# A change to a kernel

A Trainium2 kernel in Tile for eight cores. Each change is traced through the code before it is run; then its result is given, and at the end why.

## The inputs

From the reference program:

~~~python
kernel_name = 'mk_xattn_seq_d1_seqx_r4_669047'
~~~

The reference program's inputs, by name, type and shape, before any split over the cores:

~~~text
x: bfloat16 [32, 256, 320]
ctx_2048: bfloat16 [32, 120, 512]
fside_S_0: bfloat16 [256]
L0_xattn_W_q: bfloat16 [320, 320]
L0_xattn_W_k: bfloat16 [512, 320]
L0_xattn_W_v: bfloat16 [512, 320]
L0_xattn_W_k_ip: bfloat16 [512, 320]
L0_xattn_W_v_ip: bfloat16 [512, 320]
L0_xattn_W_out: bfloat16 [320, 320]
L0_xattn_b_out: bfloat16 [320]
~~~

## The kernel

This version passes the check below.

~~~python
import numpy as np
import concourse.bass as bass
from concourse import mybir
from concourse.kernels.custom_comms.operand import get_peer_info
from concourse.libnrt import PhysicalAddress, logical_to_physical_core_id
AF = mybir.ActivationFunctionType
ALU = mybir.AluOpType
AX = mybir.AxisListType
BF = mybir.dt.bfloat16
F32 = mybir.dt.float32
NB, S, C, T, TX, E, H = 4, 256, 320, 120, 116, 512, 20
def input_shard_spec():
    c = ("core_a", "core_b", "hbm")
    return {"x": (c, None, None), "ctx_2048": (c, None, None)}
def _const_tables():
    p = np.arange(128)
    tab = np.zeros((128, 34), np.float32)
    for hl in range(8):
        tab[:, hl * 4 : 4 + hl * 4] = (p // 16 == hl)[:, None]
    tab[:, 32] = (p % 32) < 16
    tab[:, 33] = (p % 32) >= 16
    return tab
def kernel(tc, ins, outs):
    nc = tc.nc
    x, ctx, fs = ins["x"], ins["ctx_2048"], ins["fside_S_0"]
    wq, wk, wv = ins["L0_xattn_W_q"], ins["L0_xattn_W_k"], ins["L0_xattn_W_v"]
    wki, wvi = ins["L0_xattn_W_k_ip"], ins["L0_xattn_W_v_ip"]
    wo, bo = ins["L0_xattn_W_out"], ins["L0_xattn_b_out"]
    out = outs[0]
    tab_d = nc.inline_tensor(_const_tables(), name="tab")
    ET = mybir.EngineType
    LO, HI = float(2.0**-60), float(2.0**60)
    LS = float(2.0**8)
    with (
        tc.sbuf_pool(name="const", bufs=1) as cp,
        tc.sbuf_pool(name="pp", bufs=12) as ppool,
        tc.sbuf_pool(name="small", bufs=2) as sm,
        tc.psum_pool(name="psS", bufs=2) as psS,
        tc.psum_pool(name="psU", bufs=2) as psU,
        tc.psum_pool(name="psW", bufs=2) as psW,
    ):
        tab = cp.tile([128, 34], F32, name="tabs")
        hm = tab[:, 0:32]
        idn = cp.tile([128, 128], BF, name="idn")
        ones = cp.tile([128, 128], BF, name="ones")
        xs = cp.tile([128, 8, 384], BF, name="xs")
        ctxs = cp.tile([128, NB, E], BF, name="ctxs")
        Wq = cp.tile([128, 3, 384], BF, name="Wq")
        Wk = cp.tile([128, 4, 384], BF, name="Wk")
        Wv = cp.tile([128, 4, C], BF, name="Wv")
        Wki = cp.tile([128, 4, 384], BF, name="Wki")
        Wvi = cp.tile([128, 4, 384], BF, name="Wvi")
        Wo = cp.tile([128, 3, C], BF, name="Wo")
        Wpc = cp.tile([128, NB, C], BF, name="Wpc")
        bob = cp.tile([128, C], BF, name="bob")
        msk = cp.tile([128, 2], BF, name="msk")
        xT = cp.tile([128, NB, 3, S], BF, name="xT")
        qT = cp.tile([128, NB, 3, S], BF, name="qT")
        ctxT = cp.tile([128, NB, 4, T], BF, name="ctxT")
        kE = cp.tile([128, NB, 3, TX], BF, name="kE")
        kO = cp.tile([128, NB, 3, TX], BF, name="kO")
        G = cp.tile([128, NB, T], BF, name="G")
        V = cp.tile([128, NB, H, 21], BF, name="V")
        rnip = cp.tile([128, 16], F32, name="rnip")
        ipx = cp.tile([16, E], BF, name="ipx")
        ipT = cp.tile([128, 4, 16], BF, name="ipT")
        kipb = cp.tile([128, 3, NB, 32], BF, name="kipb")
        vipb = cp.tile([128, 3, NB, 80], BF, name="vipb")
        aip = cp.tile([128, NB, 2, 80], F32, name="aip")
        comb = [cp.tile([128, 2, 512], BF, name=f"comb{i}") for i in range(2)]
        res = cp.tile([128, 8, C], BF, name="res")
        gath = cp.tile([128, NB, 7, 2 * C], BF, name="gath")
        lnb = cp.tile([128, 1], F32, name="lnb")
        lnb2 = cp.tile([128, 1], F32, name="lnb2")
        rmx = cp.tile([128, 2, 2, H], F32, name="rmx")
        rmn = cp.tile([128, 2, 2, H], F32, name="rmn")
        good = cp.tile([128, 4 * H], BF, name="good")
        goodb = cp.tile([128, 4 * H], BF, name="goodb")
        flag = cp.tile([1, 1], F32, name="flag")
        flags = cp.tile([1, 8], F32, name="flags")
        fsum = cp.tile([1, 1], F32, name="fsum")
        fint = cp.tile([1, 1], mybir.dt.int32, name="fint")
        res2 = cp.tile([128, 8, C], BF, name="res2")
        gath2 = cp.tile([128, 7, 8 * C], BF, name="gath2")
        def kview(w):
            return w[:, :].rearrange("(k p) c -> p k c", p=128)
        def load_x(b, eng):
            eng.dma_start(
                out=xs[:, 2 * b : 2 * b + 2, 0:C],
                in_=x[b].rearrange("(st p) c -> p st c", p=128),
            )
        nc.scalar.dma_start(out=ctxs[0:T, 0, :], in_=ctx[0])
        load_x(0, nc.sync)
        nc.scalar.dma_start(out=Wk[:, :, 0:C], in_=kview(wk))
        nc.sync.dma_start(out=Wq[:, 0:2, 0:C], in_=kview(wq[0:256, :]))
        nc.sync.dma_start(out=Wq[0:64, 2, 0:C], in_=wq[256:320, :])
        nc.sync.dma_start(out=tab[:], in_=tab_d[:, :])
        nc.scalar.preload_act_table_set("natural_log_exp_and_others")
        warm = cp.tile([128, 512], BF, name="warm")
        nc.vector.memset(warm[:], 0.0)
        nc.gpsimd.memset(idn[:], 0.0)
        nc.gpsimd.affine_select(
            out=idn[:],
            in_=idn[:],
            compare_op=ALU.not_equal,
            fill=1.0,
            base=0,
            pattern=[[-1, 128]],
            channel_multiplier=1,
        )
        nc.vector.memset(xs[:, 0:2, C:384], 0.0)
        nc.vector.memset(Wk[:, :, C:384], 0.0)
        nc.gpsimd.memset(Wq[:, :, C:384], 0.0)
        nc.gpsimd.memset(Wq[64:128, 2, :], 0.0)
        nc.gpsimd.memset(xs[:, 2:8, C:384], 0.0)
        for b in range(NB):
            nc.sync.dma_start(out=ipx[4 * b : 4 * b + 4, :], in_=ctx[b, TX:T, :])
        nc.sync.dma_start(out=Wki[:, :, 0:C], in_=kview(wki))
        nc.sync.dma_start(out=Wvi[:, :, 0:C], in_=kview(wvi))
        nc.sync.dma_start(out=Wv[:], in_=kview(wv))
        nc.sync.dma_start(out=ctxs[0:T, 1, :], in_=ctx[1])
        load_x(1, nc.sync)
        nc.sync.dma_start(out=Wo[:, 0:2, :], in_=kview(wo[0:256, :]))
        nc.sync.dma_start(out=Wo[0:64, 2, :], in_=wo[256:320, :])
        nc.sync.dma_start(out=msk[:], in_=fs[:].rearrange("(st p) -> p st", p=128))
        for b in range(NB):
            nc.sync.dma_start(out=Wpc[80:81, b, :], in_=bo[:].unsqueeze(0))
        for b in (2, 3):
            nc.sync.dma_start(out=ctxs[0:T, b, :], in_=ctx[b])
            load_x(b, nc.sync)
        nc.gpsimd.memset(ones[:], 1.0)
        nc.gpsimd.memset(lnb[:], float(np.log(0.5)))
        nc.gpsimd.memset(lnb2[:], float(0.5 * np.log(LS)))
        nc.gpsimd.memset(Wki[:, :, C:384], 0.0)
        nc.gpsimd.memset(Wvi[:, :, C:384], 0.0)
        nc.gpsimd.memset(rmx[:], 1.0)
        nc.gpsimd.memset(rmn[:], 1.0)
        nc.gpsimd.memset(vipb[:], 0.0)
        nc.gpsimd.memset(V[:, :, :, 16:17], 1.0)
        for cb in comb:
            nc.gpsimd.memset(cb[:, :, 320:384], 0.0)
            nc.gpsimd.memset(cb[:, :, 464:465], 1.0)
        def wtile(shape, dt, name):
            return psW.tile(shape, dt, name=name, tag="W")
        def prep_ctxT(b):
            ct = wtile([128, 4, 128], BF, "ct")
            for k in range(4):
                nc.tensor.transpose(
                    ct[:, k, 0:T], ctxs[0:T, b, k * 128 : (k + 1) * 128], idn[0:T, 0:T]
                )
            yield
            nc.scalar.copy(ctxT[:, b, :, :], ct[:, :, 0:T])
        def prep_xT(b):
            xt = wtile([128, 3, S], BF, "xt")
            for k in range(3):
                for st in range(2):
                    nc.tensor.transpose(
                        xt[:, k, st * 128 : (st + 1) * 128],
                        xs[:, 2 * b + st, k * 128 : (k + 1) * 128],
                        idn[:],
                    )
            yield
            nc.vector.tensor_copy(xT[:, b, :, :], xt[:])
        def prep_q(b, js, eng="act"):
            qp = wtile([128, 2, S], F32, "qp")
            for i, j in enumerate(js):
                for k in range(3):
                    nc.tensor.matmul(
                        qp[:, i, :],
                        lhsT=Wq[:, k, j * 128 : (j + 1) * 128],
                        rhs=xT[:, b, k, :],
                        start=k == 0,
                        stop=k == 2,
                    )
            yield
            dst = qT[:, b, js[0] : js[-1] + 1, :]
            if eng == "act":
                nc.scalar.mul(dst, qp[:, 0 : len(js), :], 0.25)
            else:
                nc.vector.tensor_scalar(dst, qp[:, 0 : len(js), :], 0.25, None, op0=ALU.mult)
        def prep_kG(b, js=(0, 1, 2), withG=True, split=False):
            kp = wtile([128, 4, 128], F32, "kp")
            n = len(js)
            for i, j in enumerate(js):
                for k in range(4):
                    nc.tensor.matmul(
                        kp[:, i, 0:T],
                        lhsT=Wk[:, k, j * 128 : (j + 1) * 128],
                        rhs=ctxT[:, b, k, :],
                        start=k == 0,
                        stop=k == 3,
                    )
            if withG:
                for k in range(4):
                    nc.tensor.matmul(
                        kp[0:T, 3, 0:T],
                        lhsT=ctxT[:, b, k, :],
                        rhs=ctxT[:, b, k, :],
                        start=k == 0,
                        stop=k == 3,
                    )
            yield
            sj = slice(js[0], js[-1] + 1)
            nc.scalar.mul(kE[:, b, sj, :], kp[:, 0:n, 0:TX], tab[:, 32:33])
            if split:
                nc.vector.tensor_scalar(
                    kO[:, b, sj, :], kp[:, 0:n, 0:TX], tab[:, 33:34], None, op0=ALU.mult
                )
            else:
                nc.scalar.mul(kO[:, b, sj, :], kp[:, 0:n, 0:TX], tab[:, 33:34])
            if withG:
                nc.scalar.copy(G[0:TX, b, :], kp[0:TX, 3, 0:T])
        def prep_vc(b):
            nc.gpsimd.tensor_tensor(
                V[0:TX, b, :, 17:21],
                G[0:TX, b, TX:T].unsqueeze(1).to_broadcast([TX, H, 4]),
                rnip[0:TX, 4 * b : 4 * b + 4].unsqueeze(1).to_broadcast([TX, H, 4]),
                op=ALU.mult,
            )
            yield
        def prep_v(b):
            vp = wtile([128, 512], F32, "vp")
            for k in range(4):
                nc.tensor.matmul(
                    vp[0:TX, 0:C],
                    lhsT=ctxT[:, b, k, 0:TX],
                    rhs=Wv[:, k, :],
                    start=k == 0,
                    stop=k == 3,
                )
            yield
            nc.scalar.copy(
                V[0:TX, b, :, 0:16], vp[0:TX, 0:C].rearrange("p (h d) -> p h d", d=16)
            )
        def prep_rnip():
            junk = sm.tile([16, E], BF, name="junk", bufs=1)
            n2 = sm.tile([16, 1], F32, name="n2", bufs=1)
            nc.scalar.activation(junk[:], ipx[:], AF.Square, accum_out=n2[:])
            nc.vector.tensor_scalar(n2[:], n2[:], 1e-24, float(2.0**24), op0=ALU.max, op1=ALU.mult)
            nc.scalar.activation(n2[:], n2[:], AF.Ln)
            rn = sm.tile([16, 1], F32, name="rn", bufs=1)
            nc.scalar.activation(rn[:], n2[:], AF.Exp, bias=lnb[0:16], scale=-0.5)
            dg = sm.tile([16, 16], F32, name="dg", bufs=1)
            nc.vector.tensor_scalar(
                dg[:], idn[0:16, 0:16], rn[:, 0:1], float(2.0**12), op0=ALU.mult, op1=ALU.mult
            )
            on32 = sm.tile([16, 128], F32, name="on32", bufs=1)
            nc.gpsimd.memset(on32[:], 1.0)
            rp = wtile([128, 512], F32, "rp")
            nc.tensor.matmul(rp[:, 0:16], lhsT=on32[:], rhs=dg[:], start=True, stop=True)
            yield
            nc.vector.tensor_copy(rnip[:], rp[:, 0:16])
        def prep_ipT():
            it = wtile([128, 4, 16], BF, "it")
            for k in range(4):
                nc.tensor.transpose(
                    it[:, k, :], ipx[:, k * 128 : (k + 1) * 128], idn[0:16, 0:16]
                )
            yield
            nc.vector.tensor_copy(ipT[:], it[:])
        def prep_ip(which):
            W = (Wki, Wvi)[which]
            ip = wtile([128, 512], F32, "ip")
            for j in range(3):
                for k in range(4):
                    nc.tensor.matmul(
                        ip[:, j * 16 : (j + 1) * 16],
                        lhsT=W[:, k, j * 128 : (j + 1) * 128],
                        rhs=ipT[:, k, :],
                        start=k == 0,
                        stop=k == 3,
                    )
            yield
            for j in range(3):
                nh = 8 if j < 2 else 4
                dst = (
                    kipb[:, j, :, 0 : 4 * nh]
                    if which == 0
                    else vipb[:, j, :, 32 * j : 32 * j + 4 * nh]
                )
                nc.vector.tensor_tensor(
                    dst.rearrange("p b (h n) -> p b h n", n=4),
                    ip[:, j * 16 : (j + 1) * 16]
                    .rearrange("p (b n) -> p b n", n=4)
                    .unsqueeze(2)
                    .to_broadcast([128, NB, nh, 4]),
                    hm[:, 0 : 4 * nh]
                    .rearrange("p (h n) -> p h n", n=4)
                    .unsqueeze(1)
                    .to_broadcast([128, NB, nh, 4]),
                    op=ALU.mult,
                )
        def prep_wa(b):
            wp = wtile([128, 512], F32, "wp")
            for j in range(3):
                kk = 128 if j < 2 else 64
                nc.tensor.matmul(
                    wp[0:80, 0:C],
                    lhsT=vipb[0:kk, j, b, :],
                    rhs=Wo[0:kk, j, :],
                    start=j == 0,
                    stop=j == 2,
                )
            for st in range(2):
                for j in range(3):
                    n = 32 if j < 2 else 16
                    o = C + st * 80 + j * 32
                    nc.tensor.matmul(
                        wp[:, o : o + n],
                        lhsT=qT[:, b, j, st * 128 : (st + 1) * 128],
                        rhs=kipb[:, j, b, 0:n],
                        start=True,
                        stop=True,
                    )
            yield
            nc.scalar.copy(Wpc[0:80, b, :], wp[0:80, 0:C])
            nc.scalar.copy(
                aip[:, b, :, :], wp[:, C : C + 160].rearrange("p (s f) -> p s f", s=2)
            )
        def heat(n):
            hp = psU.tile([128, 512], F32, name="hp", tag="U")
            for _ in range(n):
                nc.tensor.matmul(
                    hp[:], lhsT=warm[:, 0:128], rhs=warm[:], start=True, stop=True
                )
        Pt, Wt, St, Sp = {}, {}, {}, {}
        def unit_S(b, u):
            sp = psS.tile([128, 2, 2, S], F32, name="sp", tag="S")
            for pr in range(2):
                for i in range(2):
                    slot = 2 * u + i
                    j, rg = slot // 4, 32 * (slot % 4)
                    nc.tensor.matmul(
                        sp[0:TX, i, pr, :],
                        lhsT=(kE, kO)[pr][rg : rg + 32, b, j, :],
                        rhs=qT[rg : rg + 32, b, j, :],
                        start=True,
                        stop=True,
                    )
            Sp[b, u] = sp
        def unit_exp(b, u):
            P = ppool.tile([128, 4, S], BF, name="P")
            nc.scalar.activation(
                P[0:TX].rearrange("p (i r) s -> p i r s", r=2), Sp[b, u][0:TX], AF.Exp
            )
            Pt[b, u] = P
        def unit_U(b, u):
            P = Pt[b, u]
            W = ppool.tile([128, 4, S], BF, name="W")
            for i in range(2):
                up = psU.tile([128, 2, S], F32, name="up", tag="U")
                nc.tensor.matmul(
                    up[0:TX],
                    lhsT=G[0:TX, b, 0:TX],
                    rhs=P[0:TX, 2 * i : 2 * i + 2, :],
                    start=True,
                    stop=True,
                )
                nc.vector.tensor_tensor(
                    W[0:TX, 2 * i : 2 * i + 2, :],
                    up[0:TX],
                    P[0:TX, 2 * i : 2 * i + 2, :],
                    op=ALU.mult,
                )
            Wt[b, u] = W
        def new_stats(b):
            for nm, sh in (("l2", [128, 2, H]), ("lu", [128, 2, 2, H]), ("rq", [128, 2, H]),
                           ("g", [128, 2, H, 4]), ("gm", [128, 2, H]), ("es", [128, 2, H])):
                St[b, nm] = sm.tile(sh, F32, name=nm)
        def pv_mm(b, pv, st, hs):
            sl = slice(st * 128, (st + 1) * 128)
            for h in hs:
                nc.tensor.matmul(
                    pv[:, h * 22 : h * 22 + 21],
                    lhsT=Pt[b, h // 4][0:TX, h % 4, sl],
                    rhs=V[0:TX, b, h, :],
                    start=True,
                    stop=True,
                )
                nc.tensor.matmul(
                    pv[:, h * 22 + 21 : h * 22 + 22],
                    lhsT=Wt[b, h // 4][0:TX, h % 4, sl],
                    rhs=ones[0:TX, 0:1],
                    start=True,
                    stop=True,
                )
        def pv_evac(b, pvv, ss):
            n = ss.stop - ss.start
            l2, lu, rq, g = (St[b, nm] for nm in ("l2", "lu", "rq", "g"))
            l, qf = pvv[:, :, :, 16], pvv[:, :, :, 21]
            rl, uu = lu[:, 0, ss, :], lu[:, 1, ss, :]
            nc.scalar.activation(l2[:, ss, :], l, AF.Square, scale=1e-12)
            nc.vector.reciprocal(rl, l)
            nc.vector.tensor_tensor(uu, qf, l2[:, ss, :], op=ALU.max)
            nc.scalar.activation(rq[:, ss, :], uu, AF.Ln, scale=LS)
            nc.scalar.activation(rq[:, ss, :], rq[:, ss, :], AF.Exp, bias=lnb2[:], scale=-0.5)
            nc.vector.tensor_tensor(
                comb[b % 2][:, ss, 0:C].rearrange("p s (h d) -> p s h d", d=16),
                pvv[:, :, :, 0:16],
                rl.unsqueeze(3).to_broadcast([128, n, H, 16]),
                op=ALU.mult,
            )
            nc.vector.tensor_tensor(
                g[:, ss],
                pvv[:, :, :, 17:21],
                rq[:, ss, :].unsqueeze(3).to_broadcast([128, n, H, 4]),
                op=ALU.mult,
            )
        def fin_pv(b, st):
            if st == 0:
                new_stats(b)
            pv = wtile([128, 512], F32, "pv")
            pv_mm(b, pv, st, range(H))
            yield
            pv_evac(
                b,
                pv[:, 0:440].rearrange("p (s h e) -> p s h e", s=1, e=22),
                slice(st, st + 1),
            )
        def check_acc(b):
            lu = St[b, "lu"]
            nc.vector.tensor_tensor(rmx[:], rmx[:], lu[:], op=ALU.max)
            nc.vector.tensor_tensor(rmn[:], rmn[:], lu[:], op=ALU.min)
        def check_task(b):
            yield
            check_acc(b)
        def fin_ch1(b, eng):
            g, gm = St[b, "g"], St[b, "gm"]
            gf = g[:].rearrange("p s h n -> p s (h n)")
            eng.tensor_tensor(gf, gf, aip[:, b, :, :], op=ALU.add)
            yield
            nc.vector.tensor_reduce(gm[:], g[:], axis=AX.X, op=ALU.max)
            eng.tensor_tensor(
                g[:], g[:], gm[:].unsqueeze(3).to_broadcast([128, 2, H, 4]), op=ALU.subtract
            )
        def fin_ch2(b, eng):
            g, es = St[b, "g"], St[b, "es"]
            yield
            nc.scalar.activation(g[:], g[:], AF.Exp)
            nc.vector.tensor_reduce(es[:], g[:], axis=AX.X, op=ALU.add)
            nc.vector.reciprocal(es[:], es[:])
            eng.tensor_tensor(
                es[:], es[:], msk[:].unsqueeze(2).to_broadcast([128, 2, H]), op=ALU.mult
            )
            eng.tensor_tensor(
                comb[b % 2][:, :, 384:464].rearrange("p s (h n) -> p s h n", n=4),
                g[:],
                es[:].unsqueeze(3).to_broadcast([128, 2, H, 4]),
                op=ALU.mult,
            )
        def fin_tpA(b):
            cb = comb[b % 2]
            tp = wtile([128, 2, 3, 128], BF, "tpA")
            for st in range(2):
                for k in range(3):
                    nc.tensor.transpose(
                        tp[:, st, k, :], cb[:, st, k * 128 : (k + 1) * 128], idn[:]
                    )
            yield
            ts = sm.tile([128, 2, 3, 128], BF, name="tsA")
            nc.vector.tensor_copy(ts[:], tp[:])
            St[b, "tsA"] = ts
        def fin_tpB(b):
            cb = comb[b % 2]
            tp = wtile([128, 2, 128], BF, "tpB")
            for st in range(2):
                nc.tensor.transpose(tp[0:81, st, :], cb[:, st, 384:465], idn[:])
            yield
            ts = sm.tile([128, 2, 128], BF, name="tsB")
            nc.vector.tensor_copy(ts[0:81], tp[0:81])
            St[b, "tsB"] = ts
        def fp_res(b, st, fp):
            for k in range(3):
                n = min(128, C - k * 128)
                nc.tensor.matmul(
                    fp[:, k * 128 : k * 128 + n],
                    lhsT=xT[:, b, k, st * 128 : (st + 1) * 128],
                    rhs=idn[:, 0:n],
                    start=k == 0,
                    stop=False,
                )
        def fp_text(b, st, fp):
            for k in range(3):
                kk = 128 if k < 2 else 64
                nc.tensor.matmul(
                    fp[:, 0:C],
                    lhsT=St[b, "tsA"][0:kk, st, k, :],
                    rhs=Wo[0:kk, k, :],
                    start=False,
                    stop=False,
                )
        def fp_ip(b, st, fp):
            nc.tensor.matmul(
                fp[:, 0:C],
                lhsT=St[b, "tsB"][0:81, st, :],
                rhs=Wpc[0:81, b, :],
                start=False,
                stop=True,
            )
        def fin_fp(b, st, dst=None):
            dst = res if dst is None else dst
            fp = wtile([128, 512], F32, "fp")
            fp_res(b, st, fp)
            fp_text(b, st, fp)
            fp_ip(b, st, fp)
            yield
            nc.scalar.copy(dst[:, 2 * b + st, :], fp[:, 0:C])
        groups = [list(range(8))]
        def phys_of(arm, r):
            lg = arm.logical - arm.logical % 8 + r
            ph = logical_to_physical_core_id(lg, arm.node_id_4, trn_type="TRN2")
            return PhysicalAddress.from_phys(ph, node_id=arm.node_id_4)
        def exchange(cc, sem, slots, mine, store):
            for arm in tc.SwitchCoreId([ET.Pool, ET.SP], n=128):
                rank = arm.logical % 8
                root = phys_of(arm, 0)
                if rank == 0:
                    total = 0
                    for r in range(1, 8):
                        src = phys_of(arm, r)
                        total += bin(get_peer_info(src, root).peer_dma_mask).count("1")
                    cc.wait_entry_barrier(synchronizes=[slots])
                    cc.wait_inc(sem, total, acquire=[slots])
                    store()
                else:
                    peer = get_peer_info(arm.pa, root)
                    cc.remote_dma(
                        slots[:, rank - 1, :],
                        mine,
                        remote_sem=sem,
                        pid=peer.peer_pid,
                        routing_id=peer.peer_routing_id,
                        dma_engine_mask=peer.peer_dma_mask,
                    )
        def send(cc, b):
            def store():
                ob = out.rearrange("(r b) (st p) c -> b p r st c", b=NB, p=128)[b]
                nc.sync.dma_start(out=ob[:, 0], in_=res[:, 2 * b : 2 * b + 2, :])
                for r in range(1, 8):
                    nc.sync.dma_start(
                        out=ob[:, r],
                        in_=gath[:, b, r - 1, :].rearrange("p (st c) -> p st c", c=C),
                    )
            exchange(
                cc,
                cc.sems[b],
                gath[:, b],
                res[:, 2 * b : 2 * b + 2, :].rearrange("p s c -> p (s c)"),
                store,
            )
            yield
        def check_send(cc):
            nc.gpsimd.tensor_scalar(
                good[:], rmx[:].rearrange("p a s h -> p (a s h)"), HI, None, op0=ALU.is_le
            )
            nc.gpsimd.tensor_scalar(
                goodb[:], rmn[:].rearrange("p a s h -> p (a s h)"), LO, None, op0=ALU.is_ge
            )
            nc.gpsimd.tensor_tensor(good[:], good[:], goodb[:], op=ALU.mult)
            cq = wtile([128, 512], F32, "cq")
            nc.tensor.matmul(
                cq[0:1, 0 : 4 * H], lhsT=ones[:, 0:1], rhs=good[:], start=True, stop=True
            )
            nc.vector.tensor_reduce(flag[:], cq[0:1, 0 : 4 * H], axis=AX.X, op=ALU.add)
            cc.remote_dma_broadcast_einops(
                flags[:], flag[:], remote_sem=cc.sems[NB], repeat="R p f -> S p (R f)"
            )
        def check_recv(cc):
            cc.wait_inc(cc.sems[NB], 16, acquire=[flags[:]])
            nc.vector.tensor_reduce(fsum[:], flags[:], axis=AX.X, op=ALU.add)
            nc.vector.tensor_copy(fint[:], fsum[:])
        def run(t):
            for _ in t:
                pass
        def exact_P(b, u):
            P = ppool.tile([128, 4, S], BF, name="P")
            for st in range(2):
                sl = slice(st * 128, (st + 1) * 128)
                sp = psS.tile([128, 2, 512], F32, name="spx", tag="S")
                for i in range(2):
                    slot = 2 * u + i
                    j, rg = slot // 4, 32 * (slot % 4)
                    for pr in range(2):
                        nc.tensor.matmul(
                            sp[:, i, pr * TX : (pr + 1) * TX],
                            lhsT=qT[rg : rg + 32, b, j, sl],
                            rhs=(kE, kO)[pr][rg : rg + 32, b, j, :],
                            start=True,
                            stop=True,
                        )
                spv = sp[:, :, 0 : 2 * TX].rearrange("p i (r t) -> p i r t", t=TX)
                nm = sm.tile([128, 2, 2], F32, name="nm")
                nc.vector.tensor_reduce(nm[:], spv, axis=AX.X, op=ALU.max)
                nc.vector.tensor_scalar(nm[:], nm[:], -1.0, None, op0=ALU.mult)
                Px = sm.tile([128, 4, TX], BF, name="Px")
                for i in range(2):
                    for r in range(2):
                        nc.scalar.activation(
                            Px[:, 2 * i + r, :], spv[:, i, r, :], AF.Exp, bias=nm[:, i, r : r + 1]
                        )
                pt = wtile([128, 4, 128], BF, "pt")
                for h in range(4):
                    nc.tensor.transpose(pt[0:TX, h, :], Px[:, h, :], idn[:])
                nc.vector.tensor_copy(P[0:TX, :, sl], pt[0:TX])
            Pt[b, u] = P
        def exact_path(cc):
            for b in range(NB):
                for u in range(5):
                    exact_P(b, u)
                    unit_U(b, u)
                for t in (
                    fin_pv(b, 0),
                    fin_pv(b, 1),
                    fin_ch1(b, nc.vector),
                    fin_ch2(b, nc.vector),
                    fin_tpA(b),
                    fin_tpB(b),
                    fin_fp(b, 0, res2),
                    fin_fp(b, 1, res2),
                ):
                    run(t)
            def store():
                ob = out.rearrange("(r b) (st p) c -> p r (b st) c", b=NB, p=128)
                nc.sync.dma_start(out=ob[:, 0], in_=res2[:])
                for r in range(1, 8):
                    nc.sync.dma_start(
                        out=ob[:, r],
                        in_=gath2[:, r - 1, :].rearrange("p (q c) -> p q c", c=C),
                    )
            exchange(
                cc,
                cc.sems[NB + 1],
                gath2[:],
                res2[:].rearrange("p q c -> p (q c)"),
                store,
            )
        pre, post = {}, {}
        def add(n, t):
            post.setdefault(n, []).append(t)
        add(1, prep_rnip())
        add(1, prep_ipT())
        add(1, prep_vc(0))
        add(2, prep_ip(0))
        add(2, prep_v(0))
        add(3, prep_ip(1))
        add(4, prep_wa(0))
        for b in range(1, NB):
            n0 = 5 * (b - 1)
            add(n0, prep_ctxT(b))
            add(n0 + 1, prep_xT(b))
            add(n0 + 2, prep_kG(b))
            add(n0 + 2, prep_q(b, (0, 1)))
            add(n0 + 3, prep_vc(b))
            add(n0 + 3, prep_q(b, (2,)))
            add(n0 + 3, prep_v(b))
            add(n0 + 4, prep_wa(b))
        LAST = NB - 1
        with tc.collective(
            replica_groups=groups, shared_outs=[gath[:], gath2[:], flags[:]], sems=NB + 2
        ) as cc:
            for b in range(LAST):
                n0 = 5 * (b + 1)
                fast = b == LAST - 1
                eng = nc.vector if fast else nc.gpsimd
                add(n0, fin_pv(b, 0))
                add(n0 + (0 if fast else 1), fin_pv(b, 1))
                add(n0 + (1 if fast else 2), fin_ch1(b, eng))
                add(n0 + (1 if fast else 2), fin_tpA(b))
                add(n0 + (2 if fast else 3), fin_ch2(b, eng))
                add(n0 + (3 if fast else 4), check_task(b))
                add(n0 + (3 if fast else 4), fin_tpB(b))
                add(n0 + (3 if fast else 5), fin_fp(b, 0))
                add(n0 + (4 if fast else 6), fin_fp(b, 1))
                add(n0 + (4 if fast else 6), send(cc, b))
            with tc.manual_schedule(engines={ET.PE, ET.Activation, ET.DVE}):
                U = [(n // 5, n % 5) for n in range(5 * NB)]
                heat(7)
                run(prep_ctxT(0))
                run(prep_xT(0))
                heat(1)
                run(prep_kG(0, (0,), True, True))
                run(prep_q(0, (0,), "dve"))
                heat(1)
                unit_S(*U[0])
                unit_S(*U[1])
                unit_exp(*U[0])
                run(prep_kG(0, (1, 2), False))
                run(prep_q(0, (1, 2), "dve"))
                pv3 = None
                for n in range(5 * NB):
                    if n + 2 < 5 * NB:
                        unit_S(*U[n + 2])
                    if n + 1 < 5 * NB:
                        unit_exp(*U[n + 1])
                    unit_U(*U[n])
                    for t in post.get(n, []):
                        run(t)
                    if n >= 5 * NB - 2:
                        if pv3 is None:
                            new_stats(LAST)
                            pv3 = psS.tile([128, 2, 512], F32, name="pv3", tag="S")
                            hs = range(0, 12)
                        else:
                            hs = range(12, 16)
                        for st in range(2):
                            pv_mm(LAST, pv3[:, st, :], st, hs)
                fp3 = psS.tile([128, 2, 512], F32, name="fp3", tag="S")
                for st in range(2):
                    pv_mm(LAST, pv3[:, st, :], st, range(16, 20))
                for st in range(2):
                    fp_res(LAST, st, fp3[:, st, :])
                pv_evac(
                    LAST,
                    pv3[:, :, 0:440].rearrange("p s (h e) -> p s h e", e=22),
                    slice(0, 2),
                )
                run(fin_ch1(LAST, nc.vector))
                run(fin_tpA(LAST))
                run(fin_ch2(LAST, nc.vector))
                run(fin_tpB(LAST))
                check_acc(LAST)
                for st in range(2):
                    fp_text(LAST, st, fp3[:, st, :])
                for st in range(2):
                    fp_ip(LAST, st, fp3[:, st, :])
                nc.scalar.copy(res[:, 2 * LAST, :], fp3[:, 0, 0:C])
                nc.vector.tensor_copy(res[:, 2 * LAST + 1, :], fp3[:, 1, 0:C])
                run(send(cc, LAST))
                check_send(cc)
            check_recv(cc)
            v = nc.values_load(fint[0:1, 0:1])
            with tc.If(v < 8 * 128 * 4 * H):
                exact_path(cc)
~~~

## The check

Each version is built for the chip and then run in the instruction-level simulator with its race detector on. The run must end, and the outputs must be finite and agree with the reference within bounds. A version can fail by a data race, a semaphore race, a deadlock, NaN or inf, wrong values, a read of memory that it has not written, or a refusal by the build. The simulator fills memory that was never written with NaN and refuses most reads of bytes that still belong to an earlier tile. Tile gives a tile its slot at its first write; tiles of one tag take their slots in the order in which the code first writes them, while other ready work may be reordered; a deadlock over slots is found when the kernel is built.

## Change 1, to the kernel above

~~~diff
--- before.py
+++ after.py
@@ -80,7 +80,8 @@
         flags = cp.tile([1, 8], F32, name="flags")
         fsum = cp.tile([1, 1], F32, name="fsum")
         fint = cp.tile([1, 1], mybir.dt.int32, name="fint")
-        res2 = cp.tile([128, 8, C], BF, name="res2")
+        xsf = xs[:].rearrange("p q c -> p (q c)")[:, 0 : 8 * C]
+        res2 = xsf.rearrange("p (q c) -> p q c", c=C)
         gath2 = cp.tile([128, 7, 8 * C], BF, name="gath2")
         def kview(w):
             return w[:, :].rearrange("(k p) c -> p k c", p=128)
@@ -113,13 +114,13 @@
         nc.gpsimd.memset(Wq[:, :, C:384], 0.0)
         nc.gpsimd.memset(Wq[64:128, 2, :], 0.0)
         nc.gpsimd.memset(xs[:, 2:8, C:384], 0.0)
+        nc.sync.dma_start(out=ctxs[0:T, 1, :], in_=ctx[1])
+        load_x(1, nc.sync)
         for b in range(NB):
             nc.sync.dma_start(out=ipx[4 * b : 4 * b + 4, :], in_=ctx[b, TX:T, :])
         nc.sync.dma_start(out=Wki[:, :, 0:C], in_=kview(wki))
         nc.sync.dma_start(out=Wvi[:, :, 0:C], in_=kview(wvi))
         nc.sync.dma_start(out=Wv[:], in_=kview(wv))
-        nc.sync.dma_start(out=ctxs[0:T, 1, :], in_=ctx[1])
-        load_x(1, nc.sync)
         nc.sync.dma_start(out=Wo[:, 0:2, :], in_=kview(wo[0:256, :]))
         nc.sync.dma_start(out=Wo[0:64, 2, :], in_=wo[256:320, :])
         nc.sync.dma_start(out=msk[:], in_=fs[:].rearrange("(st p) -> p st", p=128))
@@ -139,6 +140,7 @@
         nc.gpsimd.memset(V[:, :, :, 16:17], 1.0)
         for cb in comb:
             nc.gpsimd.memset(cb[:, :, 320:384], 0.0)
+            nc.gpsimd.memset(cb[:, :, 465:512], 0.0)
             nc.gpsimd.memset(cb[:, :, 464:465], 1.0)
         def wtile(shape, dt, name):
             return psW.tile(shape, dt, name=name, tag="W")
@@ -246,6 +248,7 @@
             )
             on32 = sm.tile([16, 128], F32, name="on32", bufs=1)
             nc.gpsimd.memset(on32[:], 1.0)
+            yield
             rp = wtile([128, 512], F32, "rp")
             nc.tensor.matmul(rp[:, 0:16], lhsT=on32[:], rhs=dg[:], start=True, stop=True)
             yield
@@ -392,6 +395,7 @@
             nc.scalar.activation(l2[:, ss, :], l, AF.Square, scale=1e-12)
             nc.vector.reciprocal(rl, l)
             nc.vector.tensor_tensor(uu, qf, l2[:, ss, :], op=ALU.max)
+            yield
             nc.scalar.activation(rq[:, ss, :], uu, AF.Ln, scale=LS)
             nc.scalar.activation(rq[:, ss, :], rq[:, ss, :], AF.Exp, bias=lnb2[:], scale=-0.5)
             nc.vector.tensor_tensor(
@@ -412,7 +416,7 @@
             pv = wtile([128, 512], F32, "pv")
             pv_mm(b, pv, st, range(H))
             yield
-            pv_evac(
+            yield from pv_evac(
                 b,
                 pv[:, 0:440].rearrange("p (s h e) -> p s h e", s=1, e=22),
                 slice(st, st + 1),
@@ -435,7 +439,6 @@
             )
         def fin_ch2(b, eng):
             g, es = St[b, "g"], St[b, "es"]
-            yield
             nc.scalar.activation(g[:], g[:], AF.Exp)
             nc.vector.tensor_reduce(es[:], g[:], axis=AX.X, op=ALU.add)
             nc.vector.reciprocal(es[:], es[:])
@@ -448,6 +451,21 @@
                 es[:].unsqueeze(3).to_broadcast([128, 2, H, 4]),
                 op=ALU.mult,
             )
+            yield
+        def fin_tp(b):
+            cb = comb[b % 2]
+            tp = wtile([128, 2, 4, 128], BF, "tp")
+            for st in range(2):
+                for k in range(3):
+                    nc.tensor.transpose(
+                        tp[:, st, k, :], cb[:, st, k * 128 : (k + 1) * 128], idn[:]
+                    )
+                nc.tensor.transpose(tp[:, st, 3, :], cb[:, st, 384:512], idn[:])
+            yield
+            ts = sm.tile([128, 2, 4, 128], BF, name="ts")
+            nc.vector.tensor_copy(ts[:], tp[:])
+            St[b, "tsA"] = ts[:, :, 0:3, :]
+            St[b, "tsB"] = ts[:, :, 3, :]
         def fin_tpA(b):
             cb = comb[b % 2]
             tp = wtile([128, 2, 3, 128], BF, "tpA")
@@ -621,7 +639,7 @@
                     run(t)
             def store():
                 ob = out.rearrange("(r b) (st p) c -> p r (b st) c", b=NB, p=128)
-                nc.sync.dma_start(out=ob[:, 0], in_=res2[:])
+                nc.sync.dma_start(out=ob[:, 0], in_=res2)
                 for r in range(1, 8):
                     nc.sync.dma_start(
                         out=ob[:, r],
@@ -631,29 +649,39 @@
                 cc,
                 cc.sems[NB + 1],
                 gath2[:],
-                res2[:].rearrange("p q c -> p (q c)"),
+                xsf,
                 store,
             )
-        pre, post = {}, {}
-        def add(n, t):
-            post.setdefault(n, []).append(t)
-        add(1, prep_rnip())
-        add(1, prep_ipT())
-        add(1, prep_vc(0))
-        add(2, prep_ip(0))
-        add(2, prep_v(0))
-        add(3, prep_ip(1))
-        add(4, prep_wa(0))
-        for b in range(1, NB):
+        ev, held = {}, []
+        def add(t, *slots):
+            for n, ph in slots:
+                ev.setdefault((n, ph), []).append(t)
+        def phase(n, ph):
+            for t in ev.get((n, ph), []):
+                if ph == "C":
+                    while len(held) >= 2:
+                        run(held.pop(0))
+                    held.append(t)
+                next(t, None)
+                if ph != "C" and t in held and t.gi_frame is None:
+                    held.remove(t)
+        def pe(t, n, *more):
+            add(t, (n, "C"), (n + 1, "A"), *more)
+        add(prep_rnip(), (1, "B"), (2, "C"), (3, "B"))
+        pe(prep_ipT(), 2)
+        pe(prep_ip(0), 3)
+        pe(prep_ip(1), 4)
+        for b in range(NB):
             n0 = 5 * (b - 1)
-            add(n0, prep_ctxT(b))
-            add(n0 + 1, prep_xT(b))
-            add(n0 + 2, prep_kG(b))
-            add(n0 + 2, prep_q(b, (0, 1)))
-            add(n0 + 3, prep_vc(b))
-            add(n0 + 3, prep_q(b, (2,)))
-            add(n0 + 3, prep_v(b))
-            add(n0 + 4, prep_wa(b))
+            if b > 0:
+                pe(prep_ctxT(b), max(n0 - 1, 0))
+                pe(prep_xT(b), n0)
+                pe(prep_kG(b), n0 + 1)
+                pe(prep_q(b, (0, 1)), n0 + 1)
+                pe(prep_q(b, (2,)), n0 + 3)
+            add(prep_vc(b), (n0 + 6 if b else 3, "B"))
+            pe(prep_v(b), n0 + 3 if b else 1)
+            pe(prep_wa(b), n0 + 7 if b else 5)
         LAST = NB - 1
         with tc.collective(
             replica_groups=groups, shared_outs=[gath[:], gath2[:], flags[:]], sems=NB + 2
@@ -662,16 +690,22 @@
                 n0 = 5 * (b + 1)
                 fast = b == LAST - 1
                 eng = nc.vector if fast else nc.gpsimd
-                add(n0, fin_pv(b, 0))
-                add(n0 + (0 if fast else 1), fin_pv(b, 1))
-                add(n0 + (1 if fast else 2), fin_ch1(b, eng))
-                add(n0 + (1 if fast else 2), fin_tpA(b))
-                add(n0 + (2 if fast else 3), fin_ch2(b, eng))
-                add(n0 + (3 if fast else 4), check_task(b))
-                add(n0 + (3 if fast else 4), fin_tpB(b))
-                add(n0 + (3 if fast else 5), fin_fp(b, 0))
-                add(n0 + (4 if fast else 6), fin_fp(b, 1))
-                add(n0 + (4 if fast else 6), send(cc, b))
+                add(fin_pv(b, 0), (n0, "C"), (n0 + 1, "A"), (n0 + 1, "A2"))
+                m = n0 if fast else n0 + 2
+                add(fin_pv(b, 1), (m, "C"), (m + 1, "A"), (m + 1, "A2"))
+                m += 1
+                ch1 = fin_ch1(b, eng)
+                add(ch1, (m, "B"), (m if fast else m + 1, "B"))
+                m += 1 if fast else 2
+                add(fin_ch2(b, eng), (m, "B"))
+                add(check_task(b), (m, "B"), (m, "B"))
+                m += 1
+                pe(fin_tp(b), m)
+                m += 1
+                pe(fin_fp(b, 0), m)
+                m += 0 if fast else 1
+                pe(fin_fp(b, 1), m)
+                add(send(cc, b), (m + 1, "B"))
             with tc.manual_schedule(engines={ET.PE, ET.Activation, ET.DVE}):
                 U = [(n // 5, n % 5) for n in range(5 * NB)]
                 heat(7)
@@ -688,13 +722,15 @@
                 run(prep_q(0, (1, 2), "dve"))
                 pv3 = None
                 for n in range(5 * NB):
+                    phase(n, "A")
+                    phase(n, "A2")
+                    if n + 1 < 5 * NB:
+                        unit_exp(*U[n + 1])
                     if n + 2 < 5 * NB:
                         unit_S(*U[n + 2])
-                    if n + 1 < 5 * NB:
-                        unit_exp(*U[n + 1])
                     unit_U(*U[n])
-                    for t in post.get(n, []):
-                        run(t)
+                    phase(n, "B")
+                    phase(n, "C")
                     if n >= 5 * NB - 2:
                         if pv3 is None:
                             new_stats(LAST)
@@ -704,15 +740,19 @@
                             hs = range(12, 16)
                         for st in range(2):
                             pv_mm(LAST, pv3[:, st, :], st, hs)
+                for ph in ("A", "A2", "B", "C"):
+                    phase(5 * NB, ph)
                 fp3 = psS.tile([128, 2, 512], F32, name="fp3", tag="S")
                 for st in range(2):
                     pv_mm(LAST, pv3[:, st, :], st, range(16, 20))
                 for st in range(2):
                     fp_res(LAST, st, fp3[:, st, :])
-                pv_evac(
-                    LAST,
-                    pv3[:, :, 0:440].rearrange("p s (h e) -> p s h e", e=22),
-                    slice(0, 2),
+                run(
+                    pv_evac(
+                        LAST,
+                        pv3[:, :, 0:440].rearrange("p s (h e) -> p s h e", e=22),
+                        slice(0, 2),
+                    )
                 )
                 run(fin_ch1(LAST, nc.vector))
                 run(fin_tpA(LAST))
~~~

### Trace

1. Hunks in order:
- `res2` becomes a view of the first 8*320 = 2560 of the 3072 columns of `xs`; `xsf` is the flat view.
- The loads of `ctxs` block 1 and `xs` block 1 move ahead of the `ipx` loads.
- `comb` columns 465:512 get a memset.
- `prep_rnip` gains a yield before `rp`.
- `pv_evac` becomes a generator, called with `yield from`.
- `fin_ch2` moves its yield to the end.
- New `fin_tp` adds tags `tp` (under "W") and `ts`.
- The final exchange sends `xsf`.
- The `post` lists give way to `ev`, `held` and `phase`, with slots A, A2, B, C.
- In the loop `unit_exp` comes before `unit_S`. `phase(20, ...)` runs after the loop. The last `pv_evac` is wrapped in `run`.

2. `res2` over `xs`. The readers of `xs` are the transposes of `prep_xT`; `prep_xT(3)` issues at n=10. `fin_fp(b, st, res2)` writes only inside `tc.If`, and its residual comes from `xT`. `exact_path` reads qT, kE, kO, G, V, Wo, Wpc and xT, not `xs`. `res2` is [128, 8, 320] and `xsf` [128, 2560], which matches `gath2[:, rank - 1, :]`. Each write goes to a tracked tile after its last read, so the alias loses nothing.

3. Moved loads. Each destination is written before any traced reader: `ipx` is first read in `prep_rnip` at n=1, phase B. This closes.

4. Does `fin_tp` read unwritten bytes? `cb[:, st, 384:512]` is 384:464 from `fin_ch2`, 464 from the memset of 1.0, and 465:512 from the new memset of 0. Columns 320:384 are memset, 0:320 come from `pv_evac`. All eight transposes fill 128 partitions, so the copy of `tp` reads only written bytes. `tp` is 2*4*128*2 = 2048 bytes, exactly one bank. The bf16 rows are even and contiguous, the form in which the Trainium skill's PSUM page says each transposed element lands at its own address. The views `ts[:, :, 0:3, :]` and `ts[:, :, 3, :]` have the shapes that `fp_text` and `fp_ip` index. In SBUF, `res2` gives back 5120 bytes and two `ts` take 4096.

5. Could the two "W" slots deadlock, with PE, Activation and DVE kept in traced order? Each W generator in `ev` allocates at a C slot, after `while len(held) >= 2: run(held.pop(0))`. So at most one older tile still has unissued readers, and a third tile always finds the older of the two fully traced.
- n=0 C: ctxT(1), xT(1); both finish at 1 A.
- n=1 C: v(0), kG(1), then q(1) pops v(0) and finishes it. The later `next(t, None)` on v(0) does nothing.
- n=2 C: rnip, ipT. ipT ends at 3 A, rnip at 3 B.
- n=3 C: ip(0), q(1,(2,)), then v(1) pops ip(0).
- n=5 C: wa(0), xT(2), then pv(0,0) pops wa(0).
- n=11 C: kG(3), q(3), then tp(0) pops kG(3).
- n=12 C: wa(2), fp(0,0), then pv(1,1) pops wa(2).
- n=19 C: fp(2,0), fp(2,1), finished by `phase(20, "A")`.
A finished generator has `gi_frame` None and leaves `held`; `fin_pv` stays in it between A and A2, while its bank is still needed. `held` is empty before `fin_tpA(LAST)`. No slot cycle arises.

6. Does any read now precede its writer?
- rnip: B at 1, C at 2, copy at 3 B; prep_vc(0), added later to the same list, follows it.
- ip(0) writes `kipb` within 3 C, ip(1) writes `vipb` at 5 A, and wa(0) runs at 5 C.
- Block b>0: ctxT by 5b-5 A, kG and q at 5b-4 C, evacuated by 5b-3 A. The first S of the block is at n=5b-2. q of j=2 is evacuated by 5b-1 A and used by S of u=4 at n=5b+2. For b=1, ctxT is at 0 C, still before kG at 1 C.
- V: v(3) at 13, vc(3) at 16 B, `pv_mm(LAST)` at 18.
- aip: wa(3) at 17 C to 18 A, with the last `fin_ch1` after the loop. wa(2) at 12 precedes ch1(2) at 16.
Each writer comes first under its name.

7. Finish chain. b=0: pv at 5 and 7, evacuated 6 and 8; ch1 at 8 B and 9 B; ch2 and check at 10 B; tp 11 C, `ts` at 12 A; fp at 12 and 13; send at 14 B, after 14 A writes `res`. b=1: tp 16, fp 17 and 18, send 19 B. b=2: both pv at 15, evacuated in 16 A and A2; ch1 listed twice at 16 B, so it completes; ch2 17; tp 18; fp 19; send at (20, "B"), which the extra phase calls run. fp at 12 C finds `St[b, "tsA"]` from 12 A. `fin_ch2` and `send` do all their work on one `next`; check_task is listed twice and so gets past its yield.

8. Pools. P has 12 slots: at n=7 units 0 to 8 are allocated while block 0 is read, 9 live. Unit 17, at n=16, reuses unit 5, last read at 12 C. The stats of b=2 reuse those of b=0, finished at 10. LAST's reuse b=1's, finished at 15. Third `ts` at 19 A follows fp(0,1) at 13. `comb[0]` is read by tp(0) at 11 and rewritten at 16; `comb[1]` is read at 16 and rewritten after the loop.

9. `unit_exp` before `unit_S`: S(n+2) takes the slot of S(n), whose exp issued one trip earlier. `pv3` at n=18 takes S(18)'s slot, and `fp3` takes S(19)'s, whose exp ran at n=18. This tightens nothing.

10. Accumulation flags: every multi-matmul group still issues within one generator step, into its own bank. The new interleaving falls between whole groups, so no `first_mm` clears the bits of an unfinished sum. The two `pv` halves split by A and A2 involve reads only.

11. Pool and SP: root's wait for send(0) at 14 B precedes Pool's ch2(1) at 15 B. The peers' sends do not depend on root's later work, and sems and totals are unchanged.

12. Weighing: no fault is met. The riskiest new access is `fin_tp` reading 384:512, closed by `nc.gpsimd.memset(cb[:, :, 465:512], 0.0)`; next is the W-slot order, closed by the `held` loop. The forecast is a pass.

Verdict before the run: it passes the check (chance of passing: 88 in 100).

### Result

The version passed the check.

## Why change 1 passed

A near version deadlocked:

~~~text
concourse.bass_interp.DeadlockException: Deadlock detected!
Tile pv_523 (needed by I-524, InstMatmult from kernel.py::376) is waiting for a slot of tag 'W' of pool 'psW' (bufs=2); all of that tag's slots are held by wp_500, xt_510.
If the tiles on a line above must be live at the same time, raise bufs= for their tag or give some of them another tag.
Core 0, ins I-525, InstMatmult from kernel.py::383 deadlocked waiting for instruction I-524, InstMatmult from kernel.py::376 to start in instruction I-525
Core 0, ins I-526, InstMatmult from kernel.py::376 deadlocked waiting for instruction I-525, InstMatmult from kernel.py::383 to start in instruction I-526
[cut]
~~~

From that version to this one (the hunks that bear on the fault; 5 others are left out):

~~~diff
--- before.py
+++ after.py
@@ -653,5 +653,5 @@
                 store,
             )
-        ev = {}
+        ev, held = {}, []
         def add(t, *slots):
             for n, ph in slots:
@@ -659,7 +659,13 @@
         def phase(n, ph):
             for t in ev.get((n, ph), []):
+                if ph == "C":
+                    while len(held) >= 2:
+                        run(held.pop(0))
+                    held.append(t)
                 next(t, None)
+                if ph != "C" and t in held and t.gi_frame is None:
+                    held.remove(t)
         def pe(t, n, *more):
-            add(t, (n, "C"), (n + 1, "B"), *more)
+            add(t, (n, "C"), (n + 1, "A"), *more)
         add(prep_rnip(), (1, "B"), (2, "C"), (3, "B"))
         pe(prep_ipT(), 2)
@@ -670,5 +676,5 @@
             if b > 0:
                 pe(prep_ctxT(b), max(n0 - 1, 0))
-                pe(prep_xT(b), max(n0, 1))
+                pe(prep_xT(b), n0)
                 pe(prep_kG(b), n0 + 1)
                 pe(prep_q(b, (0, 1)), n0 + 1)
@@ -685,7 +691,7 @@
                 fast = b == LAST - 1
                 eng = nc.vector if fast else nc.gpsimd
-                add(fin_pv(b, 0), (n0, "C"), (n0 + 1, "A"), (n0 + 1, "B"))
+                add(fin_pv(b, 0), (n0, "C"), (n0 + 1, "A"), (n0 + 1, "A2"))
                 m = n0 if fast else n0 + 2
-                add(fin_pv(b, 1), (m, "C"), (m + 1, "A"), (m + 1, "B"))
+                add(fin_pv(b, 1), (m, "C"), (m + 1, "A"), (m + 1, "A2"))
                 m += 1
                 ch1 = fin_ch1(b, eng)
~~~

The place most likely to break is the third "W" tile of one C slot, with only two slots. At n=5 the C list is wa(0), xT(2), pv(0,0). The near version traced the evacuations of wp and xt at (6, "B"), after `fin_pv` had put its first evacuation step at (6, "A").

By the code, `tc.manual_schedule` covers PE, Activation and DVE. So Activation's copies of wp stood behind the Square that reads pv, and DVE's copy of xt behind `nc.vector.reciprocal(rl, l)`. Pv could not start without a slot, and no slot was freed until pv had been read. The message fits: pv_523 waits while wp_500 and xt_510 hold tag "W".

Now `while len(held) >= 2: run(held.pop(0))` traces wa(0)'s copies before pv's first matmul. In addition, `pe` puts second steps at (n + 1, "A"), where wa(0) and xT(2) were added before pv(0,0). Either change alone would likely break this cycle (not run).

Rule, from the code and the message: a waiting tile gets a slot only if the last reader of at least one of the tag's slots is not queued, on an in-order engine, behind a reader of the waiting tile.

On a chip. No chip run of this version is shown, and a pass in the simulator leaves that open.

The trace in hindsight. The forecast was right. Step 5 decided it: its n=5 entry names the same three tiles as the message, and the `held` loop. Its recounted trips hold.

Step 10 is false twice. "every multi-matmul group still issues within one generator step": fp3's two groups run over plain `fp_res`, `fp_text` and `fp_ip` calls. "into its own bank": kp is 4*128*4 = 2048 bytes, one bank, and holds four groups when three js and G are made. They are safe because each ends before the next starts there; fp3's two open groups have a bank each.

Step 11's order against ch2(1) does not matter: `cc.wait_inc` as called here only announces a count and holds no engine, so root's later reads of `gath`, its stores, wait for it.

The run settles the slot order of step 5 and the written bytes of `fin_tp`. For the `xs` alias it shows only that the build accepts it: `res2` is written and sent only inside `tc.If`, and nothing printed shows that this arm was taken. No step rested on left-out lines.

To carry over. When generators are interleaved over a two-slot tag under a manual schedule, check for each third tile that the reader freeing a slot is queued, on its own engine, ahead of every reader of that third tile.
